# A change to a kernel

A Trainium2 kernel in raw Bass. Each change is traced through the code before it is run; then its result is given, and at the end why.

## The inputs

From the reference program:

~~~python
kernel_name = 'mk_adj_resnorm_d4_adj_r2_8eb38a'
~~~

The reference program's inputs, by name, type and shape:

~~~text
x: float32 [32, 256, 128]
adj: float32 [256, 256]
L0_gnn_W1: float32 [256, 128]
L0_gnn_b1: float32 [256]
L0_gnn_g1: float32 [256]
L0_gnn_be1: float32 [256]
L0_gnn_W2: float32 [128, 256]
L0_gnn_b2: float32 [128]
L0_gnn_g2: float32 [128]
L0_gnn_be2: float32 [128]
L1_gnn_Wg0: float32 [128, 128]
L1_gnn_bg0: float32 [128]
L1_gnn_Wg1: float32 [128, 128]
L1_gnn_bg1: float32 [128]
L1_gnn_Wih: float32 [4, 512, 128]
L1_gnn_Whh: float32 [4, 512, 128]
L1_gnn_bih: float32 [4, 512]
L1_gnn_bhh: float32 [4, 512]
L2_gnn_W: float32 [128, 384]
L3_gnn_W_lin: float32 [128, 128]
L3_gnn_W_val: float32 [128, 128]
L3_gnn_a: float32 [4, 32]
L3_gnn_W_out: float32 [128, 128]
L3_gnn_src: int32 [256]
L3_gnn_dst: int32 [256]
~~~

## The kernel

This version passes the check below. Parts that the changes do not touch are left out, as marked.

~~~python
from contextlib import ExitStack
import concourse.bass as bass
from concourse import mybir
F32 = mybir.dt.float32
BF16 = mybir.dt.bfloat16
I32 = mybir.dt.int32
ALU = mybir.AluOpType
ACT = mybir.ActivationFunctionType
AX_X = mybir.AxisListType.X
P = 128
EPS = 1e-5
LOG_EPS = 1e-8
NEG = -1e30
PAIR = 2
SLOPE = 0.2
def past(t, k):
    return not isinstance(t, int) or t >= k
def over(eng, total, lag, body, ahead=None, unroll=2):
    ahead = ahead or -(-(lag + 2) // unroll) * unroll
    for t in range(ahead):
        body(t, t % unroll, t // unroll)
    with eng.Fori(ahead // unroll, total // unroll) as k:
        for u in range(unroll):
            body(k * unroll + u, u, k)
    for t in range(total, total + lag):
        body(t, t % unroll, t // unroll)
def inside(t, total):
    return not isinstance(t, int) or 0 <= t < total
def older(t, u, k, lag, total, unroll=2):
    if isinstance(t, int):
        if not 0 <= t - lag < total:
            return None
        return t - lag, (t - lag) % unroll, (t - lag) // unroll
    return t - lag, (u - lag) % unroll, k + (u - lag) // unroll
def cols(t, n):
    return slice(t * n, (t + 1) * n) if isinstance(t, int) else bass.ds(t * n, n)
def build_program(nc, x_tok, x_feat, adj, adj_t, w1_t, w2_t, cols1, cols2, wg0, bg0, wg1, bg1,
                  wih_t, whh_t, bih, bhh, w_qkv, w_lin_t, w_val_t, a, w_out_t, src, dst, edge_cols, out):
    B, N, D = x_tok.shape
    H1 = w1_t.shape[1]
    HB = H1 // P
    NB = N // P
    TOK = B * N
    T = B // PAIR
    W = PAIR * N
    STEPS = wih_t.shape[0]
    HEADS, DH = a.shape
    E = src.shape[0]
    EB = E // P
    assert D == P and W == 512 and HEADS * DH == P and B * HEADS == P and E == N
    with ExitStack() as ctx:
        def sb(name, shape, dt=F32):
            return ctx.enter_context(nc.sbuf_tensor(name, shape, dt))
        def sem(name):
            return ctx.enter_context(nc.semaphore(name))
        bank = [ctx.enter_context(nc.psum_tensor(f"bank{i}", [P, 512], F32)) for i in range(8)]
        X = sb("X", [P, TOK])
        HID = sb("HID", [P, HB, TOK])
        HL = HID[:, 0, :]
        CELL = HID[:, 1, :]
        HST = HID[:, 1, TOK // 2:TOK]
        VV = HID[:, 0, :]
        O = sb("O", [P, TOK])
        w1 = sb("w1", [P, H1])
        w2 = sb("w2", [P, HB, D])
        wg = sb("wg", [P, 2, D])
# ... lines 67 to 72 left out
        wqkv = sb("wqkv", [P, 3 * D])
# ... lines 74 to 82 left out
        ident = sb("ident", [P, P])
        identb = sb("identb", [P, P], BF16)
        cent = sb("cent", [P, P])
        mean1 = sb("mean1", [P, P])
        ones = sb("ones", [P, P])
        mbias = sb("mbias", [P, NB, 2, N], BF16)
        hmask = sb("hmask", [P, HEADS])
        cst = sb("cst", [P, 4])
        deg = sb("deg", [P, 8])
        dinv = sb("dinv", [P, NB])
        ttr = sb("ttr", [P, N])
        ring = sb("ring", [P, 16, 512])
        st1 = sb("st1", [P, HB, T * 6])
        st2 = sb("st2", [P, T * 6])
        bn = sb("bn", [P, 3, 8])
# ... lines 98 to 117 left out
        same = ring[:, 2:5, :].rearrange("p a (b e) -> p (a b) e", b=2)
        ET = aht[:, 0, :].rearrange("p (e c) -> p e c", e=EB)
        AT = aht[:, 1, :].rearrange("p (e c) -> p e c", e=EB)
        den = sb("den", [P, 2, 8])
        dgs = sb("dgs", [P, 2, P])
        bst = sb("bst", [P, 2, 4, 6])
        mv = sb("mv", [P, 2, 4, 2])
        fin = sb("fin", [P, 2, 12])
        names = ["in_adj", "in_w1", "in_w2", "in_x", "in_w", "in_e", "pool_c", "setup_pe", "dch", "ach", "xa0", "xa1",
                 "agg_ready", "agg_copied", "hpre_ready", "h_stored", "stat1", "bn1", "relu_ready", "w2_done",
                 "o_stored", "stat2", "bn2", "tmp_ready"]
        for r in "123":
            names += [f"v{r}", f"cen{r}", f"sq{r}", f"var{r}", f"lg{r}", f"rs{r}", f"ln{r}"]
        names += ["xs_g", "y0_done", "y0_copied", "z0_done", "z0_copied", "y1_done", "y1_copied", "z1_done",
                  "z1_copied", "gates_ready", "gates_read", "prod", "c_done", "tc_ready", "h_done"]
        names += ["xs_a", "qkv", "q_c", "k_c", "v_c", "s_done", "mx", "ex", "rc", "nrm", "tp", "tp_c", "av", "av_c"]
        names += ["xs_e", "xqv", "xq_c", "xv_c", "z_done", "z_c", "lr", "e_done", "e_c",
                  "tr_e", "sm_e", "exd", "att", "tr_a", "at_c",
                  "xs_o", "vt", "vt_c", "yt", "yt_c", "o_pe", "bs", "nm", "aggr_on", "st3", "lgo", "rso", "o_fin", "out0", "out1"]
# ... lines 137 to 140 left out
        h_r = lambda u, j: ring[:, 2 + 2 * u + j, :]
        x_r = lambda u: ring[:, 6 + u, :].rearrange("p (b m f) -> p b m f", b=PAIR, m=NB)
        rows4 = lambda v: v.rearrange("p (q f) -> p q f", q=4)
        v_r = lambda u: ring[:, u, :]
        sq_r = lambda u: ring[:, 4 + u, :]
        xs_r = lambda u: ring[:, 8 + u, :]
        qm = lambda u, h: O[:, (4 * u + h) * 512:(4 * u + h + 1) * 512]
        kr = lambda u: O[:, (8 + u) * 512:(9 + u) * 512]
        vr = lambda u: O[:, (10 + u) * 512:(11 + u) * 512]
        pr = lambda u: O[:, (12 + u) * 512:(13 + u) * 512]
        pt = lambda u: O[:, (14 + u) * 512:(15 + u) * 512]
        QKV_AT = 4
        def unit(t, u, j, lag, total):
            back = 1 if j >= lag else 2
            if isinstance(t, int) and not 0 <= t - back < total:
                return None
            return t - back, (u - back) % 2, (j - lag) % 8
        def win(p, i, c):
            if p == 1:
                return HL[:, cols(c, 512)]
            if p == 3:
                v = HL[:, cols(c, 4 * N)].rearrange("f (b w) -> f b w", b=4)
                return v[:, :, i:3 * (N // 3):3]
            return HL[:, cols(c, 512 * p)].rearrange("f (w p) -> f w p", p=p)[:, :, i]
        LOOPS = []
# ... lines 166 to 173 left out
        def shaped(ap, p, width):
            ap = ap[:, 0:width]
            return ap.rearrange("f (b w) -> f b w", b=4) if p == 3 else ap
        N_E = 16 * (9 + HEADS)
        pool_steps = 0
        @block.sync
        def _(sp):
# ... lines 181 to 184 left out
            def load(t, u, k):
                if past(t, 2):
                    sp.wait_ge(s["agg_ready"], t - 1)
                src_ap = x_tok[t * PAIR:(t + 1) * PAIR] if isinstance(t, int) else x_tok[bass.ds(t * PAIR, PAIR)]
                for b in range(PAIR):
                    sp.dma_start(x_r(u)[:, b], src_ap[b].rearrange("(m p) f -> p m f", p=P)).then_inc(s[f"xa{u}"], 16)
            over(sp, T, 0, load)
            for d, v in ((w2[:, :, :], w2_t.rearrange("(b p) m -> p b m", p=P)),
                         (wg[:, 0, :], wg0), (wg[:, 1, :], wg1)):
                sp.dma_start(d, v).then_inc(s["in_w2"], 16)
            for c in range(4):
                sp.dma_start(X[:, c * TOK // 4:(c + 1) * TOK // 4],
                             x_feat[:, c * TOK // 4:(c + 1) * TOK // 4]).then_inc(s["in_x"], 16)
            for d, v in ((wih[:, :, :], wih_t.rearrange("s p g -> p s g")),
                         (whh[:, :, :], whh_t.rearrange("s p g -> p s g")),
                         (wqkv[:, :], w_qkv), (wlin[:, :], w_lin_t), (wval[:, :], w_val_t), (wout[:, :], w_out_t)):
                sp.dma_start(d, v).then_inc(s["in_w"], 16)
            def store(t, u, k):
                sp.wait_ge(s["o_fin"], t + 1)
                dst_ap = out[t * PAIR:(t + 1) * PAIR] if isinstance(t, int) else out[bass.ds(t * PAIR, PAIR)]
                for b in range(PAIR):
                    sp.dma_start(dst_ap[b].rearrange("(m p) f -> p m f", p=P),
                                 ring[:, 14 + u, :].rearrange("p (b m f) -> p b m f", b=PAIR, m=NB)[:, b])\
                        .then_inc(s[f"out{u}"], 16)
            over(sp, T, 0, store)
            for u in range(2):
                sp.wait_ge(s[f"out{u}"], 16 * PAIR * T // 2)
        @block.gpsimd
        def _(pool):
            nonlocal pool_steps
            n = 0
            def made(ins):
                nonlocal n
                n += 1
                ins.then_inc(s["pool_c"], 1)
                pool.wait_ge(s["pool_c"], n)
            for d, v in ((col1[:, :, :], cols1), (col2[:, :], cols2), (bi[:, :, :], bih), (bh[:, :, :], bhh),
                         (eci[:, :, :], edge_cols)):
                pool.dma_start(d, v).then_inc(s["in_e"], 16)
            for j, v in enumerate((bg0, bg1)):
                pool.dma_start(bgb[:, j, 0, :], v.rearrange("(a f) -> a f", a=1).to_broadcast([P, D]))\
# ... lines 226 to 235 left out
                                    pattern=[[-1, P]], channel_multiplier=1))
            made(pool.memset(ones[:, :], 1.0))
            made(pool.memset(mean1[:, :], 1.0 / D))
            made(pool.memset(hmask[:, :], 0.0))
            for h in range(HEADS):
                made(pool.memset(hmask[h * DH:(h + 1) * DH, h:h + 1], float(DH) ** -0.5))
            made(pool.memset(cst[:, 0:1], EPS))
            made(pool.memset(cst[:, 1:2], LOG_EPS))
            made(pool.iota(ioi[:, :], pattern=[[1, E]], base=0, channel_multiplier=0))
            made(pool.iota(ioci[:, :], pattern=[[P, EB]], base=0, channel_multiplier=1))
            pool_steps = n
            def copies(ln, slot_free, ready):
                def body(t, u, k):
                    pool.wait_ge(s[ln], t + 1)
                    if past(t, 2):
                        pool.wait_ge(s[slot_free], t - 1)
                    pool.tensor_copy(xs_r(u), X[:, cols(t, W)]).then_inc(s[ready], 1)
                over(pool, T, 0, body)
            copies("ln1", "y0_done", "xs_g")
            copies("ln2", "qkv", "xs_a")
            copies("ln3", "xqv", "xs_e")
            pool.wait_ge(s["xqv"], T)
            copies("ln3", "o_pe", "xs_o")
        at = {}
        @block.vector
        def _(dve):
            n = 0
            def link(ins, name=None):
                nonlocal n
                n += 1
                ins.then_inc(s["dch"], 1)
                dve.wait_ge(s["dch"], n)
                if name:
                    at[name] = n
# ... lines 270 to 311 left out
            def stats1(t, u, k):
                dve.wait_ge(s["h_stored"], t + 1)
                for j in range(HB):
                    ins = dve.bn_stats(st1[:, j, cols(t, 6)], HID[:, j, cols(t, W)])
                ins.then_inc(s["stat1"], 1)
            over(dve, T, 0, stats1)
            dve.wait_ge(s["stat1"], T)
# ... lines 319 to 324 left out
            link(dve.tensor_tensor(bn[:, 0:2, 6], bn[:, 0:2, 0], bn[:, 0:2, 4], ALU.mult))
            dve.tensor_tensor(bn[:, 0:2, 5], col1[:, 2, :], bn[:, 0:2, 6], ALU.subtract).then_inc(s["bn1"], 1)
            dve.wait_ge(s["setup_pe"], 2)
            for j in range(2):
# ... lines 329 to 338 left out
            def stats2(t, u, k):
                dve.wait_ge(s["o_stored"], t + 1)
                dve.bn_stats(st2[:, cols(t, 6)], O[:, cols(t, W)]).then_inc(s["stat2"], 1)
# ... lines 342 to 349 left out
            def norm(r, add):
                def body(t, u, k):
                    if inside(t, T):
                        if past(t, 4):
                            dve.wait_ge(s["cen" + r], t - 3)
                        add(t, u).then_inc(s["v" + r], 1)
                    old = older(t, u, k, 2, T, 4)
                    if old:
                        t2, u2, _ = old
                        dve.wait_ge(s["rs" + r], t2 + 1)
                        dve.tensor_tensor(X[:, cols(t2, W)], bank[u2][:, :], sq_r(u2), ALU.mult)\
                            .then_inc(s["ln" + r], 1)
                over(dve, T, 2, body, unroll=4)
            def add1(t, u):
                dve.tensor_scalar(v_r(u), O[:, cols(t, W)], bn[:, 2, 4:5], bn[:, 2, 5:6], ALU.mult, ALU.add)\
                    .then_inc(s["tmp_ready"], 1)
                dve.wait_ge(s["tmp_ready"], t + 1)
                return dve.tensor_tensor(v_r(u), v_r(u), X[:, cols(t, W)], ALU.add)
# ... lines 368 to 420 left out
            norm("2", lambda t, u: dve.tensor_tensor(v_r(u), X[:, cols(t, W)], HL[:, cols(t, W)], ALU.add))
            def attend(t, u, k):
                for j in range(8):
                    if j == QKV_AT and inside(t, T):
                        dve.wait_ge(s["qkv"], t + 1)
                        if past(t, 2):
                            dve.wait_ge(s["av"], 8 * (t - 1))
                        dve.tensor_copy(kr(u), bank[1][:, :]).then_inc(s["k_c"], 1)
                        dve.tensor_copy(vr(u), bank[2][:, :]).then_inc(s["v_c"], 1)
                    w = unit(t, u, j, 0, T)
                    if w:
                        t0, _, j0 = w
                        dve.wait_ge(s["s_done"], 8 * t0 + (j0 + 1))
                        dve.tensor_reduce(den[:, j0 % 2, 0:2], bank[3 + j0 % 2][:, :].rearrange("p (h n) -> p h n", h=2),
                                          AX_X, ALU.max, negate=True).then_inc(s["mx"], 1)
                    w = unit(t, u, j, 1, T)
                    if w:
                        t1, _, j1 = w
                        dve.wait_ge(s["ex"], 8 * t1 + (j1 + 1))
                        dve.reciprocal(den[:, j1 % 2, 4:6], den[:, j1 % 2, 2:4]).then_inc(s["rc"], 1)
                        dve.wait_ge(s["rc"], 8 * t1 + (j1 + 1))
                        for h in range(2):
                            ins = dve.tensor_scalar(pr(j1 % 2)[:, h * N:(h + 1) * N], pr(j1 % 2)[:, h * N:(h + 1) * N],
                                                    den[:, j1 % 2, 4 + h:5 + h], None, ALU.mult)
                        ins.then_inc(s["nrm"], 1)
                    if j == 3:
                        old = older(t, u, k, 2, T)
                        if old:
                            dve.wait_ge(s["av"], 8 * old[0] + 8)
                            dve.tensor_copy(HL[:, cols(old[0], W)], bank[7][:, :]).then_inc(s["av_c"], 1)
            over(dve, T, 2, attend, 4)
            dve.wait_ge(s["av_c"], T)
            norm("3", lambda t, u: dve.tensor_tensor(v_r(u), X[:, cols(t, W)], HL[:, cols(t, W)], ALU.add))
            def edges(t, u, k):
                if inside(t, T):
                    dve.wait_ge(s["xqv"], t + 1)
                    dve.tensor_copy(VV[:, cols(t, W)], bank[2 + u][:, :]).then_inc(s["xv_c"], 1)
                old = older(t, u, k, 1, T)
                if old:
                    t1, u1, _ = old
                    dve.wait_ge(s["z_c"], t1 + 1)
                    if past(t1, 2):
                        dve.wait_ge(s["e_done"], t1 - 1)
                    dve.tensor_tensor(ring[:, 14 + u1, :], bank[4 + u1][:, :], ring[:, 12 + u1, :], ALU.max)\
                        .then_inc(s["lr"], 1)
                old = older(t, u, k, 2, T)
                if old:
                    t2, u2, _ = old
                    dve.wait_ge(s["e_done"], t2 + 1)
                    dve.tensor_copy(ET[:, :, cols(t2, PAIR * HEADS)],
                                    bank[6 + u2][:, 0:EB * PAIR * HEADS].rearrange("p (e c) -> p e c", e=EB))\
                        .then_inc(s["e_c"], 1)
# ... lines 473 to 482 left out
            def scan(o, x, y, first, op0, op1, back):
                v = (lambda z: z[:, ::-1]) if back else (lambda z: z)
                return dve.tensor_tensor_scan(v(o), v(x), v(y), first, op0, op1)
# ... lines 486 to 537 left out
        def _(act):
            n = 0
            def link(ins):
                nonlocal n
                n += 1
                ins.then_inc(s["ach"], 1)
                act.wait_ge(s["ach"], n)
# ... lines 545 to 547 left out
            def agg(t, u, k):
                if inside(t, T):
                    act.wait_ge(s["agg_ready"], t + 1)
                    if past(t, 2):
                        act.wait_ge(s["hpre_ready"], t - 1)
                    act.activation(agg_t(u), bank[u][:, :], ACT.Copy).then_inc(s["agg_copied"], 1)
                old = older(t, u, k, 1, T)
                if old:
                    t1, u1, _ = old
                    act.wait_ge(s["hpre_ready"], t1 + 1)
                    for j in range(HB):
                        ins = act.activation(HID[:, j, cols(t1, W)], bank[2 + 2 * u1 + j][:, :], ACT.Identity,
                                             bias=col1[:, 0, j:j + 1])
                    ins.then_inc(s["h_stored"], 1)
            act.wait_ge(s["in_e"], N_E)
# ... lines 563 to 566 left out
            def layer2(t, u, k):
                if inside(t, T):
                    if past(t, 2):
                        act.wait_ge(s["w2_done"], t - 1)
                    for j in range(HB):
                        ins = act.activation(h_r(u, j), HID[:, j, cols(t, W)], ACT.Relu, scale=bn[:, j, 4:5],
                                             bias=bn[:, j, 5:6])
                    ins.then_inc(s["relu_ready"], 1)
                old = older(t, u, k, 1, T)
# ... lines 576 to 583 left out
            def norm(r):
                def body(t, u, k):
                    if inside(t, T):
                        act.wait_ge(s["cen" + r], t + 1)
                        if past(t, 4):
                            act.wait_ge(s["ln" + r], t - 3)
                        act.activation(sq_r(u), bank[u][:, :], ACT.Square).then_inc(s["sq" + r], 1)
                    old = older(t, u, k, 1, T, 4)
                    if old:
                        t1, u1, _ = old
                        act.wait_ge(s["var" + r], t1 + 1)
                        act.activation(sq_r(u1), bank[4 + u1][:, :], ACT.Ln, bias=cst[:, 0:1])\
                            .then_inc(s["lg" + r], 1)
                        act.wait_ge(s["lg" + r], t1 + 1)
                        act.activation(sq_r(u1), sq_r(u1), ACT.Exp, scale=-0.5).then_inc(s["rs" + r], 1)
                over(act, T, 1, body, unroll=4)
# ... lines 600 to 640 left out
            norm("2")
            def attend(t, u, k):
                for j in range(8):
                    if j == QKV_AT and inside(t, T):
                        act.wait_ge(s["qkv"], t + 1)
                        if past(t, 2):
                            act.wait_ge(s["s_done"], 8 * (t - 1))
                        for h in range(HEADS):
                            ins = act.activation(qm(u, h), bank[0][:, :], ACT.Copy, scale=hmask[:, h:h + 1])
                        ins.then_inc(s["q_c"], 1)
                    w = unit(t, u, j, 0, T)
                    if w:
                        t0, _, j0 = w
                        act.wait_ge(s["mx"], 8 * t0 + (j0 + 1))
                        if j0 >= 2 or past(t0, 1):
                            act.wait_ge(s["tp"], 8 * t0 + (j0 - 1))
                        for h in range(2):
                            ins = act.activation(pr(j0 % 2)[:, h * N:(h + 1) * N],
                                                 bank[3 + j0 % 2][:, h * N:(h + 1) * N], ACT.Exp,
                                                 bias=den[:, j0 % 2, h:h + 1], accum_out=den[:, j0 % 2, 2 + h:3 + h])
                        ins.then_inc(s["ex"], 1)
                    w = unit(t, u, j, 2, T)
                    if w:
                        t2, _, j2 = w
                        act.wait_ge(s["tp"], 8 * t2 + (j2 + 1))
                        if j2 >= 2 or past(t2, 1):
                            act.wait_ge(s["av"], 8 * t2 + (j2 - 1))
                        act.activation(pt(j2 % 2), bank[5 + j2 % 2][:, :], ACT.Copy).then_inc(s["tp_c"], 1)
            over(act, T, 2, attend, 4)
            norm("3")
            def edges(t, u, k):
                if inside(t, T):
                    act.wait_ge(s["xqv"], t + 1)
                    if past(t, 2):
                        act.wait_ge(s["z_done"], t - 1)
                    act.activation(ring[:, 10 + u, :], bank[u][:, :], ACT.Copy).then_inc(s["xq_c"], 1)
                old = older(t, u, k, 1, T)
                if old:
                    t1, u1, _ = old
                    act.wait_ge(s["z_done"], t1 + 1)
                    act.activation(ring[:, 12 + u1, :], bank[4 + u1][:, :], ACT.Copy, scale=SLOPE)\
                        .then_inc(s["z_c"], 1)
# ... lines 683 to 702 left out
        def _(pe):
            def mm(o, l, r, first=True, last=True):
                return pe.matmul(o, l, r, start=first, stop=last)
# ... lines 706 to 740 left out
            def layer2(t, u, k):
                if inside(t, T):
                    pe.wait_ge(s["relu_ready"], t + 1)
                    if past(t, 2):
                        pe.wait_ge(s["o_stored"], t - 1)
                    for j in range(HB):
                        ins = mm(bank[u][:, :], w2[:, j, :], h_r(u, j), j == 0, j == HB - 1)
                    ins.then_inc(s["w2_done"], 1)
            over(pe, T, 0, layer2)
            def norm(r):
                def body(t, u, k):
                    if inside(t, T):
                        pe.wait_ge(s["v" + r], t + 1)
                        if past(t, 4):
                            pe.wait_ge(s["ln" + r], t - 3)
                        mm(bank[u][:, :], cent[:, :], v_r(u)).then_inc(s["cen" + r], 1)
                    old = older(t, u, k, 1, T, 4)
                    if old:
                        t1, u1, _ = old
                        pe.wait_ge(s["sq" + r], t1 + 1)
                        if past(t1, 4):
                            pe.wait_ge(s["lg" + r], t1 - 3)
                        mm(bank[4 + u1][:, :], mean1[:, :], sq_r(u1)).then_inc(s["var" + r], 1)
                over(pe, T, 1, body, 8, unroll=4)
# ... lines 765 to 845 left out
            norm("2")
            def attend(t, u, k):
                for j in range(8):
                    if j == QKV_AT and inside(t, T):
                        pe.wait_ge(s["xs_a"], t + 1)
                        if past(t, 1):
                            pe.wait_ge(s["q_c"], t)
                            pe.wait_ge(s["k_c"], t)
                            pe.wait_ge(s["v_c"], t)
                        mm(bank[0][:, :], wqkv[:, 0:D], xs_r(u))
                        mm(bank[1][:, :], wqkv[:, D:2 * D], xs_r(u))
                        for q in range(4):
                            ins = mm(bank[2][:, q * P:(q + 1) * P], xs_r(u)[:, q * P:(q + 1) * P], wqkv[:, 2 * D:3 * D])
                        ins.then_inc(s["qkv"], 1)
                    w = unit(t, u, j, 0, T)
                    if w:
                        t0, u0, j0 = w
                        b, r, hp = j0 // 4, j0 // 2 % 2, j0 % 2
                        if j0 == 0:
                            pe.wait_ge(s["q_c"], t0 + 1)
                            pe.wait_ge(s["k_c"], t0 + 1)
                            pe.wait_ge(s["v_c"], t0 + 1)
                        if j0 >= 2 or past(t0, 1):
                            pe.wait_ge(s["ex"], 8 * t0 + (j0 - 1))
                        o = bank[3 + j0 % 2]
                        mm(o[:, :], identb[:, :], mbias[:, r].rearrange("p a n -> p (a n)"), True, False)
                        for h in range(2):
                            ins = mm(o[:, h * N:(h + 1) * N], qm(u0, 2 * hp + h)[:, b * N + r * P:b * N + (r + 1) * P],
                                     kr(u0)[:, b * N:(b + 1) * N], False, h == 1)
                        ins.then_inc(s["s_done"], 1)
                    w = unit(t, u, j, 2, T)
                    if w:
                        t2, u2, j2 = w
                        pe.wait_ge(s["nrm"], 8 * t2 + (j2 + 1))
                        if j2 >= 2 or past(t2, 1):
                            pe.wait_ge(s["tp_c"], 8 * t2 + (j2 - 1))
                        for q in range(4):
                            ins = pe.transpose(bank[5 + j2 % 2][:, q * P:(q + 1) * P],
                                               pr(j2 % 2)[:, q * P:(q + 1) * P], ident[:, :])
                        ins.then_inc(s["tp"], 1)
                    w = unit(t, u, j, 3, T)
                    if w:
                        t3, u3, j3 = w
                        b, r, hp = j3 // 4, j3 // 2 % 2, j3 % 2
                        pe.wait_ge(s["tp_c"], 8 * t3 + (j3 + 1))
                        if j3 == 0 and past(t3, 1):
                            pe.wait_ge(s["av_c"], t3)
                        for h in range(2):
                            c = DH * (2 * hp + h)
                            for m in range(NB):
                                ins = mm(bank[7][c:c + DH, b * N + r * P:b * N + (r + 1) * P],
                                         vr(u3)[:, (b * NB + m) * D + c:(b * NB + m) * D + c + DH],
                                         pt(j3 % 2)[:, (h * NB + m) * P:(h * NB + m + 1) * P], m == 0, m == NB - 1)
                        ins.then_inc(s["av"], 1)
            pe.wait_ge(s["ln2"], T)
            over(pe, T, 2, attend, 4)
            pe.wait_ge(s["tp_c"], 8 * T)
            norm("3")
            def edges(t, u, k):
                if inside(t, T):
                    pe.wait_ge(s["xs_e"], t + 1)
                    if past(t, 2):
                        pe.wait_ge(s["xq_c"], t - 1)
                        pe.wait_ge(s["xv_c"], t - 1)
                    for q in range(4):
                        mm(bank[u][:, q * P:(q + 1) * P], xs_r(u)[:, q * P:(q + 1) * P], wlin[:, :])
                    for q in range(4):
                        ins = mm(bank[2 + u][:, q * P:(q + 1) * P], xs_r(u)[:, q * P:(q + 1) * P], wval[:, :])
                    ins.then_inc(s["xqv"], 1)
                old = older(t, u, k, 1, T)
                if old:
                    t1, u1, _ = old
                    pe.wait_ge(s["xq_c"], t1 + 1)
                    if past(t1, 2):
                        pe.wait_ge(s["lr"], t1 - 1)
                    for b in range(PAIR):
                        for m in range(NB):
                            ins = mm(bank[4 + u1][:, b * E:(b + 1) * E],
                                     ring[:, 10 + u1, (b * NB + m) * P:(b * NB + m + 1) * P],
                                     sum1[:, m, :], m == 0, m == NB - 1)
                    ins.then_inc(s["z_done"], 1)
                old = older(t, u, k, 2, T)
                if old:
                    t2, u2, _ = old
                    pe.wait_ge(s["lr"], t2 + 1)
                    if past(t2, 2):
                        pe.wait_ge(s["e_c"], t2 - 1)
                    for e in range(EB):
                        for b in range(PAIR):
                            c = (e * PAIR + b) * HEADS
                            ins = mm(bank[6 + u2][:, c:c + HEADS],
                                     ring[:, 14 + u2, b * E + e * P:b * E + (e + 1) * P], abd[:, :])
                    ins.then_inc(s["e_done"], 1)
# ... lines 939 to 985 left out
def kernel(**inputs):
# ... lines 987 to 1010 left out
    for name, v in laid.items():
        arrays["in_" + name] = np.ascontiguousarray(v)
        aps[name] = nc.dram_tensor("in_" + name, v.shape, mybir.dt.from_np(v.dtype), kind="ExternalInput").ap()
    aps["out"] = nc.dram_tensor("out_x", x.shape, F32, kind="ExternalOutput").ap()
# ... lines 1015 to 1018 left out
~~~

## The check

Each version is built for the chip and then run in the instruction-level simulator with its race detector on. The run must end, and the outputs must be finite and agree with the reference within bounds. A version can fail by a data race, a semaphore race, a deadlock, NaN or inf, wrong values, a read of memory that it has not written, or a refusal by the build. The simulator fills memory that was never written with NaN and refuses most reads of bytes that still belong to an earlier tile.

## Change 1, to the kernel above

~~~diff
--- before.py
+++ after.py
@@ -2,6 +2,7 @@
 import concourse.bass as bass
 from concourse import mybir
 F32 = mybir.dt.float32
+F32R = mybir.dt.float32r
 BF16 = mybir.dt.bfloat16
 I32 = mybir.dt.int32
 ALU = mybir.AluOpType
@@ -55,12 +56,8 @@
             return ctx.enter_context(nc.semaphore(name))
         bank = [ctx.enter_context(nc.psum_tensor(f"bank{i}", [P, 512], F32)) for i in range(8)]
         X = sb("X", [P, TOK])
-        HID = sb("HID", [P, HB, TOK])
-        HL = HID[:, 0, :]
-        CELL = HID[:, 1, :]
-        HST = HID[:, 1, TOK // 2:TOK]
-        VV = HID[:, 0, :]
-        O = sb("O", [P, TOK])
+        HL = sb("HL", [P, TOK])
+        VV = HL
         w1 = sb("w1", [P, H1])
         w2 = sb("w2", [P, HB, D])
         wg = sb("wg", [P, 2, D])
@@ -86,7 +83,6 @@
         mean1 = sb("mean1", [P, P])
         ones = sb("ones", [P, P])
         mbias = sb("mbias", [P, NB, 2, N], BF16)
-        hmask = sb("hmask", [P, HEADS])
         cst = sb("cst", [P, 4])
         deg = sb("deg", [P, 8])
         dinv = sb("dinv", [P, NB])
@@ -118,11 +114,19 @@
         same = ring[:, 2:5, :].rearrange("p a (b e) -> p (a b) e", b=2)
         ET = aht[:, 0, :].rearrange("p (e c) -> p e c", e=EB)
         AT = aht[:, 1, :].rearrange("p (e c) -> p e c", e=EB)
-        den = sb("den", [P, 2, 8])
+        den = sb("den", [P, 8, 6])
         dgs = sb("dgs", [P, 2, P])
         bst = sb("bst", [P, 2, 4, 6])
         mv = sb("mv", [P, 2, 4, 2])
         fin = sb("fin", [P, 2, 12])
+        with ExitStack() as first:
+            H1B = first.enter_context(nc.sbuf_tensor("H1B", [P, TOK], F32))
+            O = first.enter_context(nc.sbuf_tensor("O", [P, TOK], F32))
+        HID = (HL, H1B)
+        CELL = H1B[:, :]
+        HST = H1B[:, TOK // 2:TOK]
+        stk = sb("stk", [P, 2, 2, HEADS, 512], F32R)
+        spl = sb("spl", [P, 2, 4, 512], F32R)
         names = ["in_adj", "in_w1", "in_w2", "in_x", "in_w", "in_e", "pool_c", "setup_pe", "dch", "ach", "xa0", "xa1",
                  "agg_ready", "agg_copied", "hpre_ready", "h_stored", "stat1", "bn1", "relu_ready", "w2_done",
                  "o_stored", "stat2", "bn2", "tmp_ready"]
@@ -130,7 +134,8 @@
             names += [f"v{r}", f"cen{r}", f"sq{r}", f"var{r}", f"lg{r}", f"rs{r}", f"ln{r}"]
         names += ["xs_g", "y0_done", "y0_copied", "z0_done", "z0_copied", "y1_done", "y1_copied", "z1_done",
                   "z1_copied", "gates_ready", "gates_read", "prod", "c_done", "tc_ready", "h_done"]
-        names += ["xs_a", "qkv", "q_c", "k_c", "v_c", "s_done", "mx", "ex", "rc", "nrm", "tp", "tp_c", "av", "av_c"]
+        names += ["xs_a", "q_pe", "k_pe", "v_pe", "q_hi", "k_hi", "q_lo", "k_lo", "v_c", "stk0", "stk1", "s_done",
+                  "mx", "ex", "tp", "tp_c", "av", "rc", "nrm", "ot", "ot_c"]
         names += ["xs_e", "xqv", "xq_c", "xv_c", "z_done", "z_c", "lr", "e_done", "e_c",
                   "tr_e", "sm_e", "exd", "att", "tr_a", "at_c",
                   "xs_o", "vt", "vt_c", "yt", "yt_c", "o_pe", "bs", "nm", "aggr_on", "st3", "lgo", "rso", "o_fin", "out0", "out1"]
@@ -144,12 +149,11 @@
         v_r = lambda u: ring[:, u, :]
         sq_r = lambda u: ring[:, 4 + u, :]
         xs_r = lambda u: ring[:, 8 + u, :]
-        qm = lambda u, h: O[:, (4 * u + h) * 512:(4 * u + h + 1) * 512]
-        kr = lambda u: O[:, (8 + u) * 512:(9 + u) * 512]
-        vr = lambda u: O[:, (10 + u) * 512:(11 + u) * 512]
-        pr = lambda u: O[:, (12 + u) * 512:(13 + u) * 512]
-        pt = lambda u: O[:, (14 + u) * 512:(15 + u) * 512]
-        QKV_AT = 4
+        pr = lambda j: ring[:, j % 4, :]
+        pt = lambda j: ring[:, 4 + j % 4, :]
+        vr = lambda u: ring[:, 10 + u, :]
+        aw = lambda u: ring[:, 12 + u, :]
+        Q_AT, K_AT, V_AT, V_COPY_AT, OT_AT, OT_COPY_AT = 0, 1, 3, 4, 5, 6
         def unit(t, u, j, lag, total):
             back = 1 if j >= lag else 2
             if isinstance(t, int) and not 0 <= t - back < total:
@@ -199,6 +203,17 @@
                          (whh[:, :, :], whh_t.rearrange("s p g -> p s g")),
                          (wqkv[:, :], w_qkv), (wlin[:, :], w_lin_t), (wval[:, :], w_val_t), (wout[:, :], w_out_t)):
                 sp.dma_start(d, v).then_inc(s["in_w"], 16)
+            def stack(t, u, k):
+                for name in ("q_hi", "k_hi", "q_lo", "k_lo"):
+                    sp.wait_ge(s[name], t + 1)
+                for h in range(HEADS):
+                    if h % 2 == 0 and past(t, 2):
+                        sp.wait_ge(s["s_done"], 8 * t + (4 * (h // 2) - 12))
+                    for r, (q, w) in enumerate(((0, 2), (0, 3), (1, 2), (1, 3))):
+                        sp.dma_start(stk[r * DH:(r + 1) * DH, u, :, h, :].bitcast(F32),
+                                     spl[h * DH:(h + 1) * DH, u, q:w + 1:w - q, :].bitcast(F32))\
+                            .then_inc(s[f"stk{h // 2}"], 16)
+            over(sp, T, 0, stack)
             def store(t, u, k):
                 sp.wait_ge(s["o_fin"], t + 1)
                 dst_ap = out[t * PAIR:(t + 1) * PAIR] if isinstance(t, int) else out[bass.ds(t * PAIR, PAIR)]
@@ -236,9 +251,6 @@
                                     pattern=[[-1, P]], channel_multiplier=1))
             made(pool.memset(ones[:, :], 1.0))
             made(pool.memset(mean1[:, :], 1.0 / D))
-            made(pool.memset(hmask[:, :], 0.0))
-            for h in range(HEADS):
-                made(pool.memset(hmask[h * DH:(h + 1) * DH, h:h + 1], float(DH) ** -0.5))
             made(pool.memset(cst[:, 0:1], EPS))
             made(pool.memset(cst[:, 1:2], LOG_EPS))
             made(pool.iota(ioi[:, :], pattern=[[1, E]], base=0, channel_multiplier=0))
@@ -252,7 +264,7 @@
                     pool.tensor_copy(xs_r(u), X[:, cols(t, W)]).then_inc(s[ready], 1)
                 over(pool, T, 0, body)
             copies("ln1", "y0_done", "xs_g")
-            copies("ln2", "qkv", "xs_a")
+            copies("ln2", "v_pe", "xs_a")
             copies("ln3", "xqv", "xs_e")
             pool.wait_ge(s["xqv"], T)
             copies("ln3", "o_pe", "xs_o")
@@ -312,7 +324,7 @@
             def stats1(t, u, k):
                 dve.wait_ge(s["h_stored"], t + 1)
                 for j in range(HB):
-                    ins = dve.bn_stats(st1[:, j, cols(t, 6)], HID[:, j, cols(t, W)])
+                    ins = dve.bn_stats(st1[:, j, cols(t, 6)], HID[j][:, cols(t, W)])
                 ins.then_inc(s["stat1"], 1)
             over(dve, T, 0, stats1)
             dve.wait_ge(s["stat1"], T)
@@ -421,35 +433,47 @@
             norm("2", lambda t, u: dve.tensor_tensor(v_r(u), X[:, cols(t, W)], HL[:, cols(t, W)], ALU.add))
             def attend(t, u, k):
                 for j in range(8):
-                    if j == QKV_AT and inside(t, T):
-                        dve.wait_ge(s["qkv"], t + 1)
-                        if past(t, 2):
-                            dve.wait_ge(s["av"], 8 * (t - 1))
-                        dve.tensor_copy(kr(u), bank[1][:, :]).then_inc(s["k_c"], 1)
-                        dve.tensor_copy(vr(u), bank[2][:, :]).then_inc(s["v_c"], 1)
+                    for at_j, pe_done, hi, lo, x, scale in ((Q_AT, "q_pe", "q_hi", "q_lo", 0, DH ** -0.5),
+                                                            (K_AT, "k_pe", "k_hi", "k_lo", 1, 1.0)):
+                        if j == at_j and inside(t, T):
+                            dve.wait_ge(s[pe_done], t + 1)
+                            dve.wait_ge(s[hi], t + 1)
+                            if past(t, 2):
+                                for g in range(2):
+                                    dve.wait_ge(s[f"stk{g}"], 128 * t - 128)
+                            dve.scalar_tensor_tensor(spl[:, u, 2 * x + 1, :], bank[x][:, :], scale,
+                                                     spl[:, u, 2 * x, :].bitcast(F32), ALU.mult, ALU.subtract)\
+                                .then_inc(s[lo], 1)
                     w = unit(t, u, j, 0, T)
                     if w:
                         t0, _, j0 = w
                         dve.wait_ge(s["s_done"], 8 * t0 + (j0 + 1))
-                        dve.tensor_reduce(den[:, j0 % 2, 0:2], bank[3 + j0 % 2][:, :].rearrange("p (h n) -> p h n", h=2),
+                        dve.tensor_reduce(den[:, j0, 0:2], bank[3 + j0 % 2][:, :].rearrange("p (h n) -> p h n", h=2),
                                           AX_X, ALU.max, negate=True).then_inc(s["mx"], 1)
-                    w = unit(t, u, j, 1, T)
+                    w = unit(t, u, j, 4, T)
                     if w:
-                        t1, _, j1 = w
-                        dve.wait_ge(s["ex"], 8 * t1 + (j1 + 1))
-                        dve.reciprocal(den[:, j1 % 2, 4:6], den[:, j1 % 2, 2:4]).then_inc(s["rc"], 1)
-                        dve.wait_ge(s["rc"], 8 * t1 + (j1 + 1))
-                        for h in range(2):
-                            ins = dve.tensor_scalar(pr(j1 % 2)[:, h * N:(h + 1) * N], pr(j1 % 2)[:, h * N:(h + 1) * N],
-                                                    den[:, j1 % 2, 4 + h:5 + h], None, ALU.mult)
-                        ins.then_inc(s["nrm"], 1)
-                    if j == 3:
+                        t4, u4, j4 = w
+                        hp, q = j4 // 4, j4 % 4
+                        dve.wait_ge(s["av"], 8 * t4 + (j4 + 1))
+                        dve.reciprocal(den[:, j4, 4:6], den[:, j4, 2:4]).then_inc(s["rc"], 1)
+                        dve.wait_ge(s["rc"], 8 * t4 + (j4 + 1))
+                        c = q * P + hp * 2 * DH
+                        dve.tensor_tensor(aw(u4)[:, c:c + 2 * DH].rearrange("p (h d) -> p h d", d=DH),
+                                          bank[7 - 5 * (j4 % 2)][:, c:c + 2 * DH].rearrange("p (h d) -> p h d", d=DH),
+                                          den[:, j4, 4:6].rearrange("p (h o) -> p h o", o=1).to_broadcast([P, 2, DH]),
+                                          ALU.mult).then_inc(s["nrm"], 1)
+                    if j == V_COPY_AT and inside(t, T):
+                        dve.wait_ge(s["v_pe"], t + 1)
+                        if past(t, 2):
+                            dve.wait_ge(s["av"], 8 * (t - 1))
+                        dve.tensor_copy(vr(u), bank[0][:, :]).then_inc(s["v_c"], 1)
+                    if j == OT_COPY_AT:
                         old = older(t, u, k, 2, T)
                         if old:
-                            dve.wait_ge(s["av"], 8 * old[0] + 8)
-                            dve.tensor_copy(HL[:, cols(old[0], W)], bank[7][:, :]).then_inc(s["av_c"], 1)
+                            dve.wait_ge(s["ot"], old[0] + 1)
+                            dve.tensor_copy(HL[:, cols(old[0], W)], bank[1][:, :]).then_inc(s["ot_c"], 1)
             over(dve, T, 2, attend, 4)
-            dve.wait_ge(s["av_c"], T)
+            dve.wait_ge(s["ot_c"], T)
             norm("3", lambda t, u: dve.tensor_tensor(v_r(u), X[:, cols(t, W)], HL[:, cols(t, W)], ALU.add))
             def edges(t, u, k):
                 if inside(t, T):
@@ -556,7 +580,7 @@
                     t1, u1, _ = old
                     act.wait_ge(s["hpre_ready"], t1 + 1)
                     for j in range(HB):
-                        ins = act.activation(HID[:, j, cols(t1, W)], bank[2 + 2 * u1 + j][:, :], ACT.Identity,
+                        ins = act.activation(HID[j][:, cols(t1, W)], bank[2 + 2 * u1 + j][:, :], ACT.Identity,
                                              bias=col1[:, 0, j:j + 1])
                     ins.then_inc(s["h_stored"], 1)
             act.wait_ge(s["in_e"], N_E)
@@ -569,7 +593,7 @@
                     if past(t, 2):
                         act.wait_ge(s["w2_done"], t - 1)
                     for j in range(HB):
-                        ins = act.activation(h_r(u, j), HID[:, j, cols(t, W)], ACT.Relu, scale=bn[:, j, 4:5],
+                        ins = act.activation(h_r(u, j), HID[j][:, cols(t, W)], ACT.Relu, scale=bn[:, j, 4:5],
                                              bias=bn[:, j, 5:6])
                     ins.then_inc(s["relu_ready"], 1)
                 old = older(t, u, k, 1, T)
@@ -641,31 +665,33 @@
             norm("2")
             def attend(t, u, k):
                 for j in range(8):
-                    if j == QKV_AT and inside(t, T):
-                        act.wait_ge(s["qkv"], t + 1)
-                        if past(t, 2):
-                            act.wait_ge(s["s_done"], 8 * (t - 1))
-                        for h in range(HEADS):
-                            ins = act.activation(qm(u, h), bank[0][:, :], ACT.Copy, scale=hmask[:, h:h + 1])
-                        ins.then_inc(s["q_c"], 1)
+                    for at_j, pe_done, hi, x, scale in ((Q_AT, "q_pe", "q_hi", 0, DH ** -0.5),
+                                                        (K_AT, "k_pe", "k_hi", 1, 1.0)):
+                        if j == at_j and inside(t, T):
+                            act.wait_ge(s[pe_done], t + 1)
+                            if past(t, 2):
+                                for g in range(2):
+                                    act.wait_ge(s[f"stk{g}"], 128 * t - 128)
+                            act.activation(spl[:, u, 2 * x, :], bank[x][:, :], ACT.Copy, scale=scale)\
+                                .then_inc(s[hi], 1)
                     w = unit(t, u, j, 0, T)
                     if w:
                         t0, _, j0 = w
                         act.wait_ge(s["mx"], 8 * t0 + (j0 + 1))
-                        if j0 >= 2 or past(t0, 1):
-                            act.wait_ge(s["tp"], 8 * t0 + (j0 - 1))
+                        if j0 >= 4 or past(t0, 1):
+                            act.wait_ge(s["tp"], 8 * t0 + (j0 - 3))
                         for h in range(2):
-                            ins = act.activation(pr(j0 % 2)[:, h * N:(h + 1) * N],
+                            ins = act.activation(pr(j0)[:, h * N:(h + 1) * N],
                                                  bank[3 + j0 % 2][:, h * N:(h + 1) * N], ACT.Exp,
-                                                 bias=den[:, j0 % 2, h:h + 1], accum_out=den[:, j0 % 2, 2 + h:3 + h])
+                                                 bias=den[:, j0, h:h + 1], accum_out=den[:, j0, 2 + h:3 + h])
                         ins.then_inc(s["ex"], 1)
                     w = unit(t, u, j, 2, T)
                     if w:
                         t2, _, j2 = w
                         act.wait_ge(s["tp"], 8 * t2 + (j2 + 1))
-                        if j2 >= 2 or past(t2, 1):
-                            act.wait_ge(s["av"], 8 * t2 + (j2 - 1))
-                        act.activation(pt(j2 % 2), bank[5 + j2 % 2][:, :], ACT.Copy).then_inc(s["tp_c"], 1)
+                        if j2 >= 4 or past(t2, 1):
+                            act.wait_ge(s["av"], 8 * t2 + (j2 - 3))
+                        act.activation(pt(j2), bank[5 + j2 % 2][:, :], ACT.Copy).then_inc(s["tp_c"], 1)
             over(act, T, 2, attend, 4)
             norm("3")
             def edges(t, u, k):
@@ -846,60 +872,75 @@
             norm("2")
             def attend(t, u, k):
                 for j in range(8):
-                    if j == QKV_AT and inside(t, T):
-                        pe.wait_ge(s["xs_a"], t + 1)
-                        if past(t, 1):
-                            pe.wait_ge(s["q_c"], t)
-                            pe.wait_ge(s["k_c"], t)
-                            pe.wait_ge(s["v_c"], t)
-                        mm(bank[0][:, :], wqkv[:, 0:D], xs_r(u))
-                        mm(bank[1][:, :], wqkv[:, D:2 * D], xs_r(u))
+                    for at_j, x, done in ((Q_AT, 0, "q_pe"), (K_AT, 1, "k_pe")):
+                        if j == at_j and inside(t, T):
+                            pe.wait_ge(s["xs_a"], t + 1)
+                            if x == 0 and past(t, 1):
+                                pe.wait_ge(s["v_c"], t)
+                            if x == 1 and past(t, 3):
+                                pe.wait_ge(s["ot_c"], t - 2)
+                            mm(bank[x][:, :], wqkv[:, x * D:(x + 1) * D], xs_r(u)).then_inc(s[done], 1)
+                    if j == V_AT and inside(t, T):
+                        for name in ("q_hi", "q_lo"):
+                            pe.wait_ge(s[name], t + 1)
                         for q in range(4):
-                            ins = mm(bank[2][:, q * P:(q + 1) * P], xs_r(u)[:, q * P:(q + 1) * P], wqkv[:, 2 * D:3 * D])
-                        ins.then_inc(s["qkv"], 1)
+                            ins = mm(bank[0][:, q * P:(q + 1) * P], xs_r(u)[:, q * P:(q + 1) * P], wqkv[:, 2 * D:3 * D])
+                        ins.then_inc(s["v_pe"], 1)
                     w = unit(t, u, j, 0, T)
                     if w:
                         t0, u0, j0 = w
-                        b, r, hp = j0 // 4, j0 // 2 % 2, j0 % 2
-                        if j0 == 0:
-                            pe.wait_ge(s["q_c"], t0 + 1)
-                            pe.wait_ge(s["k_c"], t0 + 1)
-                            pe.wait_ge(s["v_c"], t0 + 1)
+                        hp, b, r = j0 // 4, j0 // 2 % 2, j0 % 2
+                        if j0 % 4 == 0:
+                            pe.wait_ge(s[f"stk{hp}"], 128 * t0 + 128)
                         if j0 >= 2 or past(t0, 1):
                             pe.wait_ge(s["ex"], 8 * t0 + (j0 - 1))
                         o = bank[3 + j0 % 2]
                         mm(o[:, :], identb[:, :], mbias[:, r].rearrange("p a n -> p (a n)"), True, False)
                         for h in range(2):
-                            ins = mm(o[:, h * N:(h + 1) * N], qm(u0, 2 * hp + h)[:, b * N + r * P:b * N + (r + 1) * P],
-                                     kr(u0)[:, b * N:(b + 1) * N], False, h == 1)
+                            ins = mm(o[:, h * N:(h + 1) * N], stk[:, u0, 0, 2 * hp + h, b * N + r * P:b * N + (r + 1) * P],
+                                     stk[:, u0, 1, 2 * hp + h, b * N:(b + 1) * N], False, h == 1)
                         ins.then_inc(s["s_done"], 1)
                     w = unit(t, u, j, 2, T)
                     if w:
                         t2, u2, j2 = w
-                        pe.wait_ge(s["nrm"], 8 * t2 + (j2 + 1))
+                        pe.wait_ge(s["ex"], 8 * t2 + (j2 + 1))
                         if j2 >= 2 or past(t2, 1):
                             pe.wait_ge(s["tp_c"], 8 * t2 + (j2 - 1))
                         for q in range(4):
                             ins = pe.transpose(bank[5 + j2 % 2][:, q * P:(q + 1) * P],
-                                               pr(j2 % 2)[:, q * P:(q + 1) * P], ident[:, :])
+                                               pr(j2)[:, q * P:(q + 1) * P], ident[:, :])
                         ins.then_inc(s["tp"], 1)
                     w = unit(t, u, j, 3, T)
                     if w:
                         t3, u3, j3 = w
-                        b, r, hp = j3 // 4, j3 // 2 % 2, j3 % 2
+                        hp, b, r = j3 // 4, j3 // 2 % 2, j3 % 2
                         pe.wait_ge(s["tp_c"], 8 * t3 + (j3 + 1))
-                        if j3 == 0 and past(t3, 1):
-                            pe.wait_ge(s["av_c"], t3)
+                        if j3 == 0:
+                            pe.wait_ge(s["v_c"], t3 + 1)
+                        if j3 >= 2 or past(t3, 1):
+                            pe.wait_ge(s["nrm"], 8 * t3 + (j3 - 1))
                         for h in range(2):
                             c = DH * (2 * hp + h)
                             for m in range(NB):
-                                ins = mm(bank[7][c:c + DH, b * N + r * P:b * N + (r + 1) * P],
-                                         vr(u3)[:, (b * NB + m) * D + c:(b * NB + m) * D + c + DH],
-                                         pt(j3 % 2)[:, (h * NB + m) * P:(h * NB + m + 1) * P], m == 0, m == NB - 1)
+                                ins = mm(bank[7 - 5 * (j3 % 2)][:, (2 * b + r) * P + c:(2 * b + r) * P + c + DH],
+                                         pt(j3)[:, (h * NB + m) * P:(h * NB + m + 1) * P],
+                                         vr(u3)[:, (b * NB + m) * D + c:(b * NB + m) * D + c + DH], m == 0, m == NB - 1)
                         ins.then_inc(s["av"], 1)
+                    if j == OT_AT:
+                        old = older(t, u, k, 2, T)
+                        if old:
+                            t2, u2, _ = old
+                            pe.wait_ge(s["nrm"], 8 * t2 + 8)
+                            if inside(t, T):
+                                for name in ("k_hi", "k_lo"):
+                                    pe.wait_ge(s[name], t + 1)
+                            for q in range(4):
+                                ins = pe.transpose(bank[1][:, q * P:(q + 1) * P], aw(u2)[:, q * P:(q + 1) * P],
+                                                   ident[:, :])
+                            ins.then_inc(s["ot"], 1)
             pe.wait_ge(s["ln2"], T)
             over(pe, T, 2, attend, 4)
-            pe.wait_ge(s["tp_c"], 8 * T)
+            pe.wait_ge(s["ot_c"], T)
             norm("3")
             def edges(t, u, k):
                 if inside(t, T):
~~~

### Trace

1. The hunks in diff order.
- Adds `F32R`. Drops the one `HID` tensor; `HL` becomes its own tensor, and `VV = HL`.
- Drops `hmask`. `den` becomes `[P, 8, 6]`.
- `H1B` and `O` are allocated and released; `stk` and `spl` come after them. `HID` becomes a tuple.
- Semaphores: `q_pe`, `k_pe`, `v_pe`, `q_hi`, `k_hi`, `q_lo`, `k_lo`, `stk0`, `stk1`, `ot`, `ot_c` come in; `qkv`, `q_c`, `k_c`, `av_c` go.
- Ring slots: `pr` 0-3, `pt` 4-7, `vr` 10-11, `aw` 12-13.
- SP gains `stack`: 16 DMAs per tile.
- Pool: the `hmask` memsets go, and the xs slot waits on `v_pe`.
- DVE, ACT and PE `attend` are rewritten over banks 0-7.

2. Shapes. `W = 512` gives N=256. The four 32-partition row blocks of `stk` give HEADS=4, DH=32. `B * HEADS == P` gives B=32, TOK=8192, T=16. `H1B` and `O` take 32 KiB per partition each. `stk` takes 2·2·4·512·4 = 32 KiB and `spl` takes 16 KiB, so the two fit in the released 64 KiB. The older form held 96 KiB for `HID` and `O`; the new one holds 32+64, so growth is small.

3. Do late users of `H1B` or `O` meet the new writers? The first `spl` write follows `q_pe`, which follows `pe.wait_ge(s["ln2"], T)`. Stage 2 normalisation comes after the LSTM and after stage 1's reads of `O` on each compute engine. The SP writes into `stk` follow `k_lo`. The printed order holds. Left-out gcn and lstm lines may touch `HID`, and those are not judged.

4. Operands. `spl` is written as f32r by ACT and by `scalar_tensor_tensor`, whose only PSUM input is `bank[x]`; the other input is SBUF. The DVE waits on `hi` first, so reading `spl` plane 2x is ordered, and ACT and DVE do not read the bank together. The DMAs bitcast both sides to F32, so there is no cast, and they step partitions in dim 0 only.

5. Values. Slices `q:w+1:w-q` give planes (0,2), (0,3), (1,2), (1,3), which are hi·hi, hi·lo, lo·hi and lo·lo across four 32-row blocks. Their K=128 sum is the full product of the split operands. The scale DH^-0.5 is on both q parts. Mask and scores share one group: the first matmul starts and the two others accumulate.

6. Units are now j = 4hp+2b+r. The AV output is at column `(2b+r)*P + c` of bank `7-5*(j%2)`, with heads 2hp and 2hp+1. DVE reads `q*P + hp*64`, q=j%4=2b+r, which is the same place. A later `start` clears bits, not data, and each group is finished before the next opens. PE waits `nrm >= 8t+j-1`, so unit j-2 in the same bank has been read.

7. `pr(j)`: ACT waits `tp >= 8t+j-3`, so unit j-4 has been transposed. `pt(j)`: ACT waits `av >= 8t+j-3`, the same distance. `den[:, j]`: the reciprocal of (t-1, j) sits four units after its reduce, and the DVE waits `rc` before it goes on to reduce (t, j). ACT's accumulator write follows that reduce's `mx`. This is ordered.

8. Banks 0 and 1. Body 3: Q waits `v_c >= 3`, so V of tile 2 is copied. K waits `ot_c >= 1`, so the transpose from body 2 (old tile 0) is copied. V waits `q_hi`, `q_lo >= 4`. OT in body 3 waits `nrm >= 16`, `k_hi >= 4` and `k_lo >= 4`. `aw(u)` of tile 0 is transposed in body 2 and copied at j=6; tile 2 first writes that slot in body 3 at j=4. The banks and slots are guarded.

9. Does anything wait in a circle? Body 2: PE Q, ACT `q_hi`, DVE `q_lo`, then PE unit (1,0) needs `stk0 >= 256`, from stack(1), which needs `k_lo >= 2` from body 1. OT of tile 0 needs `nrm` 8, done by DVE at j=3 from `av` 8, which PE gives at j=2. The tail drops the `inside` waits. No circle. At the end both PE and DVE wait `ot_c >= 16` before stage 3, so ring 0-7 and the banks are free.

10. Stack slots in `stk`. Tile t, heads 0-1, waits `s_done >= 8t-12`, which is four units of tile t-2; heads 2-3 wait `8t-8`, all eight. Data reuse of `stk[:, u]` is safe. `spl[:, u]` is rewritten after `stk{g} >= 128t-128`, the nominal total for tiles up to t-2.

11. Do those counts name definite DMAs? Each group adds 8·16 = 128 per tile, and both tile parities share `stk0` and `stk1`. The Trainium skill's DMA page says that DMAs of one issuing engine do not complete in order, and that two in flight on one semaphore can fill each other's count.

12. `stk0`: stack(t+1) needs `k_hi >= t+2`. ACT gives it in body t+1 at j=1, after unit (t,0), which waited `mx`, so `s_done >= 8t+1`. PE reached that only after `stk0 >= 128t+128`. Group 0 of tile t has landed before group 0 of tile t+1 is issued.

13. `stk1`, with t=4. PE waits `stk1 >= 640` only in body 5 at j=4 (`if j0 % 4 == 0`). Stack(5) needs `k_lo >= 6`, given in body 5 at j=1. That DVE op waits `stk1 >= 128*5-128 = 512`, which covers tiles 0-3 only. SP's own wait before heads 2-3 of tile 5 is `s_done >= 40-8 = 32`, all of tile 3 and nothing of tile 4.

14. Is there another edge that closes tile 4's group 1 before then? SP never waits on `stk1`. The four name waits and `s_done` carry only the 512 level. So the eight group 1 DMAs of tile 4 and the eight of tile 5 may be in flight together. Increments of tile 5 can lift the count to 640 while one engine's share of tile 4 is missing. PE would then read `stk[:, 0, :, 2]` too early. The ACT and DVE waits for 128t-128 have the same hole: their `stk1` total for tile t-2 can be helped by tile t-1.

15. Weighing. Banks, slots, values and the absence of a cycle hold in the printed lines. The weak place is `stk1`, split by head pair and not by tile parity, unlike `xa0`/`xa1` and `out0`/`out1`. In likely timing tile 4's copies land well before tile 5's, so values would come out right, but a detector working by order should report the wait. The forecast is a semaphore race on `stk1`; doubt remains over whether the simulator treats one queue's DMAs as ordered.

Verdict before the run: it fails with a semaphore race (chance of passing: 42 in 100).

### Result

The version failed with a semaphore race.

~~~text
SemaphoreRace: SP (I-143) increments semaphore 170:stk1 from 128 to 144 and is not ordered after PE (I-5093)'s wait for it >= 128, which can be met by SP (I-123) (incremented it to 16), SP (I-124) (incremented it to 32), SP (I-125) (incremented it to 48), SP (I-126) (incremented it to 64), SP (I-127) (incremented it to 80), SP (I-128) (incremented it to 96), SP (I-129) (incremented it to 112), SP (I-130) (incremented it to 128) and also by SP (I-124) (incremented it to 32), SP (I-125) (incremented it to 48), SP (I-126) (incremented it to 64), SP (I-127) (incremented it to 80), SP (I-128) (incremented it to 96), SP (I-129) (incremented it to 112), SP (I-130) (incremented it to 128) and this update: on hardware the wait may pass after either.
~~~

## Trying a fix

Steps 13 to 15 found this on `stk1`; the message shows it already at tile 1. I-123 to I-130 are tile 0's group 1, I-143 starts tile 1's. SP must wait for the previous total; that also settles the `128 * t - 128` waits.

~~~diff
--- before.py
+++ after.py
@@ -208,4 +208,6 @@
                     sp.wait_ge(s[name], t + 1)
                 for h in range(HEADS):
+                    if h == 2 and past(t, 1):
+                        sp.wait_ge(s["stk1"], 128 * t)
                     if h % 2 == 0 and past(t, 2):
                         sp.wait_ge(s["s_done"], 8 * t + (4 * (h // 2) - 12))
~~~

Tile t's group 1 is now issued after SP has counted all 128·t earlier increments, so every uncounted increment follows the counted ones for PE, ACT and DVE. `stk0` already has that order through PE's wait, `mx` and `k_hi`. The new wait needs only DMAs already issued, so no circle arises. The remaining risk is a fault behind this one: reuse of the `H1B` and `O` bytes in left-out lines, or f32r accuracy. Chance of passing: 80 in 100.

The patched version passed the check.

The run confirms that the race on `stk1` is gone and that no other fault shows in the check; the patched version was not run on a chip. The patch cures the fault. It gives up the overlap of group 1 DMAs of neighbouring tiles. "SP must wait for the previous total" is too strong. With `stk1` shared, a wait for `s_done >= 8 * t - 3`, which PE reaches only past its group 1 wait for tile t-1, would also give the order, and one semaphore for each parity would need neither wait. `stk0` needed no mending, by step 12.

## Why change 1 failed

The deciding rule is in the Trainium skill's DMA page: DMAs of one issuing engine need not complete in order, and two in flight on one semaphore can fill each other's count. On a chip PE could therefore read `stk` before head 2's rows have landed, so a run could be harmed (not run). Before the change no DMA stood here: ACT and DVE wrote `qm` and `kr` and counted on `q_c` and `k_c`.

The trace in hindsight. The trace's forecast was right. Steps 11 to 14 decided it and hold: shared parities, then no edge from PE's group 1 wait to the next tile's stack. The trace worked it at tiles 4 and 5; the message shows the same pair at tiles 0 and 1, where `past(t, 2)` leaves out even the `s_done` wait. Step 12's clearing of `stk0` also holds.

The result settles step 15's doubt for this wait: the checker does not take the `stk1` increments of these DMAs of one queue as ordered. Step 3 left the gcn and lstm lines unjudged, and step 15's "land well before" is a guess about timing. The second hole in step 14, the ACT and DVE waits, is closed in the patched version: tile t-1's group 1 is issued only after tile t-2's has been counted.

To carry over. When successive DMAs count on one semaphore, check for each wait that some edge keeps the DMAs that it does not count from being issued until the wait has passed or the increments that it counts have arrived. Do this for each group separately, since here `stk0` had such an edge and `stk1` had none.
